# A change to a kernel

A Trainium2 kernel in raw Bass for eight cores. Each change is traced through the code before it is run; then its result is given, and at the end why.

## The inputs

From the reference program:

~~~python
kernel_name = 'mk_seq_postln_d1_jaxref_2048_2bb85c'
def setup_inputs(seed: int = 0):
    np.random.seed(seed)
    _w = jnp.asarray
    def _L0_attn_setup():
        import jax, jax.numpy as jnp
        import numpy as np
        DIM = 2048
        B, T = (8, 2048)
        def _layernorm(x, g, b, eps=1e-05):
            m = jnp.mean(x, axis=-1, keepdims=True)
            v = jnp.mean(jnp.square(x - m), axis=-1, keepdims=True)
            return (x - m) / jnp.sqrt(v + eps) * g + b
        def _shift(x):
            return jnp.pad(x[:, :-1, :], ((0, 0), (1, 0), (0, 0)))
        key = jax.random.key(seed)
        ks = jax.random.split(key, 16)
        d = DIM
        s = 0.02
        inp = {'x': jax.random.normal(ks[0], (B, T, d), dtype=jnp.float32), 'ln1_g': jnp.ones((d,), jnp.float32), 'ln1_b': jnp.zeros((d,), jnp.float32), 'ln2_g': jnp.ones((d,), jnp.float32), 'ln2_b': jnp.zeros((d,), jnp.float32), 'tm_w': jnp.zeros((d,), jnp.float32), 'tm_u': jnp.zeros((d,), jnp.float32), 'tm_mu_r': jax.random.uniform(ks[1], (d,), jnp.float32), 'tm_mu_k': jax.random.uniform(ks[2], (d,), jnp.float32), 'tm_mu_v': jax.random.uniform(ks[3], (d,), jnp.float32), 'tm_Wr': jax.random.normal(ks[4], (d, d), jnp.float32) * s, 'tm_Wk': jax.random.normal(ks[5], (d, d), jnp.float32) * s, 'tm_Wv': jax.random.normal(ks[6], (d, d), jnp.float32) * s, 'tm_Wout': jax.random.normal(ks[7], (d, d), jnp.float32) * s, 'cm_mu_r': jax.random.uniform(ks[8], (d,), jnp.float32), 'cm_mu_k': jax.random.uniform(ks[9], (d,), jnp.float32), 'cm_Wr': jax.random.normal(ks[10], (d, d), jnp.float32) * s, 'cm_Wk': jax.random.normal(ks[11], (d, d), jnp.float32) * s, 'cm_Wv': jax.random.normal(ks[12], (d, d), jnp.float32) * s}
        return inp
    _L0_attn_in = _L0_attn_setup()
    def _L0_ffn_setup():
        import jax, jax.numpy as jnp
        import numpy as np
        B, S, D_IN, D_OUT = (4, 2048, 2048, 2048)
        EPS = 1e-10
        key = jax.random.key(seed)
        kx, kw, kb = jax.random.split(key, 3)
        x = jax.random.normal(kx, (B, S, D_IN), dtype=jnp.float32)
        weight = jax.random.normal(kw, (D_OUT, D_IN), dtype=jnp.float32) * 0.02
        bias = jax.random.normal(kb, (D_OUT,), dtype=jnp.float32) * 0.02
        return {'x': x, 'weight': weight, 'bias': bias}
    _L0_ffn_in = _L0_ffn_setup()
    _d = {
        "L0_attn_x": _L0_attn_in["x"],
        "L0_attn_ln1_g": _L0_attn_in["ln1_g"],
        "L0_attn_ln1_b": _L0_attn_in["ln1_b"],
        "L0_attn_ln2_g": _L0_attn_in["ln2_g"],
        "L0_attn_ln2_b": _L0_attn_in["ln2_b"],
        "L0_attn_tm_w": _L0_attn_in["tm_w"],
        "L0_attn_tm_u": _L0_attn_in["tm_u"],
        "L0_attn_tm_mu_r": _L0_attn_in["tm_mu_r"],
        "L0_attn_tm_mu_k": _L0_attn_in["tm_mu_k"],
        "L0_attn_tm_mu_v": _L0_attn_in["tm_mu_v"],
        "L0_attn_tm_Wr": _L0_attn_in["tm_Wr"],
        "L0_attn_tm_Wk": _L0_attn_in["tm_Wk"],
        "L0_attn_tm_Wv": _L0_attn_in["tm_Wv"],
        "L0_attn_tm_Wout": _L0_attn_in["tm_Wout"],
        "L0_attn_cm_mu_r": _L0_attn_in["cm_mu_r"],
        "L0_attn_cm_mu_k": _L0_attn_in["cm_mu_k"],
        "L0_attn_cm_Wr": _L0_attn_in["cm_Wr"],
        "L0_attn_cm_Wk": _L0_attn_in["cm_Wk"],
        "L0_attn_cm_Wv": _L0_attn_in["cm_Wv"],
        "L0_ffn_weight": _L0_ffn_in["weight"],
        "L0_ffn_bias": _L0_ffn_in["bias"],
    }
    _x0 = _d["L0_attn_x"]
    _d["L0_attn_x"] = jax.random.normal(jax.random.fold_in(jax.random.key(seed), 1), (4, 2048, 2048), dtype=_x0.dtype)
    del _x0
    return _d
~~~

## The kernel

This version passes the check below. Parts that the changes do not touch are left out, as marked.

~~~python
import math
import numpy as np
import concourse.bass as bass
import concourse.mybir as mybir
from concourse.bass_utils import run_bass_kernel_spmd
F32 = mybir.dt.float32
BF16 = mybir.dt.bfloat16
FP8 = mybir.dt.float8e4
AF = mybir.ActivationFunctionType
ALU = mybir.AluOpType
AX = mybir.AxisListType
D = 2048
CH = 16
SL = 16
W = 342
T = 3 * W
XP = 344
# ... lines 18 to 24 stand in the diff
V_G1, V_B1, V_G2, V_B2, V_U, V_MU, V_CMU, V_FB, V_MASK = 0, 1, 2, 3, 4, 5, 8, 10, 11
def _f32(x):
    return np.float32(x)
def unit_order():
    order = [(w, s, b) for b in range(3) for w in "rkv" for s in range(HEAD)]
    order += [(w, s, b) for s in range(HEAD, SL) for w in "rkv" for b in range(3)]
    order += [("o", s, b) for b in range(3) for s in range(SL)]
    order += [("ck", s, b) for b in range(3) for s in range(SL)]
    for s in range(SL - TAIL):
        for w in ("cr", "cv"):
            order += [(w, s, b) for b in range(3)]
    order += [(w, s, b) for b in range(3) for s in range(SL - TAIL, SL) for w in ("cr", "cv")]
    order += [("f8", s, b) for b in range(3) for s in range(SL)]
# ... lines 38 to 48 stand in the diff
        else:
            dve += 1
            counts[key] = dve
    return counts
EV = eviction_counts()
MPOS = {"k": 0, "v": 1, "r": 2}
def load_key(w, s, b):
    return (w, s // 2) if w == "f8" else (w, s)
def load_plan():
    keys, last_unit = [], {}
    for i, unit in enumerate(ORDER):
        key = load_key(*unit)
        if key not in keys:
# ... lines 62 to 64 left out
    rkv = ring1 + [16, 17] + [ring1[i % 7] for i in range(48 - EARLY)]
    freed = rkv[41:48]
# ... lines 67 to 69 left out
    for i, key in enumerate(keys):
        if key[0] in "rkv":
            slots.append(rkv[i])
        elif key[0] in ("o", "ck"):
            slots.append(by_o[key[1]])
        elif key == ("f8", 7):
# ... lines 76 to 80 left out
    for i, key in enumerate(keys):
# ... lines 82 to 87 left out
LOADS, SLOT, LANDED, FREE_AT = load_plan()
LOAD = {key: i for i, key in enumerate(LOADS)}
def square_order():
    pairs = [(n, p) for n in (3, 4, 5) for p in range(8)]
    pairs += [(6 + b, s // 2 - 1) for s in range(2, SL - TAIL, 2) for b in range(3)]
    for b in range(3):
        pairs += [(6 + b, s // 2 - 1) for s in range(SL - TAIL, SL) if s % 2 == 0] + [(6 + b, 7)]
    return pairs + [(n, p) for n in (9, 10, 11) for p in range(8)]
SQUARES = square_order()
SQI = {pair: i for i, pair in enumerate(SQUARES)}
# ... lines 98 to 100 left out
def lo_of(stage, b):
    if b:
        return 0
    return 1 if stage in ("r", "k", "v", "o") else 2
def build_program():
    nc = bass.Bass("TRN2", target_bir_lowering=False)
    xB = nc.dram_tensor("xB", [3, 128, CH, XP], F32, kind="ExternalInput").ap()
    wt = {w: nc.dram_tensor(f"wt_{w}", [SL, 128, CH, 128], F32, kind="ExternalInput").ap()
          for w in ("r", "k", "v", "o", "ck", "cr", "cv")}
    wtf = nc.dram_tensor("wt_ffn", [SL, 128, CH, 128], F32, kind="ExternalInput").ap()
    vec_d = nc.dram_tensor("vecs", [128, 12, CH], F32, kind="ExternalInput").ap()
    outB = nc.dram_tensor("outB", [3, 128, CH, XP], F32, kind="ExternalOutput").ap()
    x1s = nc.dram_tensor("x1s", [3, 128, CH, XP], F32, kind="Internal").ap()
    wts = nc.dram_tensor("wts", [SL // 2, 128, 2, CH, 128], FP8, kind="Internal").ap()
    B0 = (nc.sbuf_base + 31) // 32 * 32
    def at(name, shape, dtype, o):
        end = B0 + o + int(np.prod(shape[1:])) * mybir.dt.size(dtype)
        assert end <= nc.sbuf_top, (name, end)
        return nc.alloc_sbuf_tensor_at(name, shape, dtype, offset=B0 + o)
    mb = at("mb", [128, CH, T], BF16, 0)
    M = at("M", [128, 3, 3, CH, XP], BF16, 33024)
    za = at("za", [128, CH, XP], F32, 10816)
    zb = [at(f"zb{j}", [128, 8, XP], F32, 33024 + 11008 * (3 * j + 2)) for j in range(2)]
    X = at("X", [128, 3, 17, XP], F32, 33024)
    Xh = at("Xh", [128, 3, 17, 2 * XP], BF16, 33024)
    x4h = [at("x4a", [128, 3, 8, XP], F32, 103200), at("x4b", [128, 3, 8, XP], F32, 0)]
    GRID = 103456
    wsl = [at(f"wsl{j}", [128, CH, 128], BF16, GRID + 4096 * j) for j in range(16)]
    w8 = [at(f"w8_{j}", [128, 2, CH, 128], FP8, GRID + 4096 * j) for j in range(16)]
    RS = GRID + 14 * 4096
    r_t = at("r_t", [128, 3, XP], F32, RS + 3 * 1376)
# ... lines 132 to 138 stand in the diff
    o_ = XIN + 11264
# ... lines 140 to 146 stand in the diff
    al = at("al", [128, 2, 344], F32, o_); o_ += 2752
    be = at("be", [128, 2, 344], F32, o_); o_ += 2752
    ones = at("ones", [128, 128], F32, o_); o_ += 512
    vec = at("vec", [128, 12, CH], F32, o_); o_ += 768
    ush = at("ush", [128, CH], F32, o_); o_ += 64
    absacc = at("absacc", [128, 32], F32, o_); o_ += 128
    absacc1 = at("absacc1", [128, 1], F32, o_); o_ += 32
    theta = at("theta", [128, 1], F32, o_); o_ += 32
    scale_t = at("scale_t", [128, 1], F32, o_); o_ += 32
    S_at.append((o_, o_ + 2752))
    c1 = {}
    c2 = {}
    for n in ("mug", "ng", "mub", "nb"):
        c1[n] = at("c1" + n, [128, 3, CH], F32, o_); o_ += 192
        c2[n] = at("c2" + n, [128, 2, CH], F32, o_); o_ += 128
    zs1 = at("zs1", [128, CH, 2], F32, o_); o_ += 128
    gx1 = at("gx1", [128, CH], F32, o_); o_ += 64
    gx2 = at("gx2", [128, CH], F32, o_); o_ += 64
    zs = at("zs", [128, CH, 2], F32, o_); o_ += 128
    S = [at(f"S{i}", [128, 2, 344], F32, first) for i, (first, _) in enumerate(S_at)]
    S2 = [at(f"S2{i}", [128, 2, 344], F32, second) for i, (_, second) in enumerate(S_at)]
    ps = [nc.alloc_psum_tensor(f"ps{i}", [128, 512], F32) for i in range(8)]
    P_SUM, P_SQ = 6, 7
    def sem(name):
# ... lines 171 to 177 stand in the diff
    s_msq, s_var, s_rs, s_ab = sem("s_msq"), sem("s_var"), sem("s_rs"), sem("s_ab")
# ... lines 179 to 186 stand in the diff
    s_sq, s_fS, s_fQ, s_sf = sem("s_sq"), sem("s_fS"), sem("s_fQ"), sem("s_sf")
    s_x1s = [[sem(f"s_x1s{b}{g}") for g in range(4)] for b in range(3)]
    s_xo = [[sem(f"s_xo{b}{g}") for g in range(4)] for b in range(3)]
    s_x4 = [[sem(f"s_x4_{b}{g}") for g in range(4)] for b in range(3)]
    s_zs, s_halo = sem("s_zs"), sem("s_halo")
    s_a2, s_lk, s_lr, s_gx = sem("s_a2"), sem("s_lk"), sem("s_lr"), sem("s_gx")
# ... lines 193 to 199 stand in the diff
            return [(b, 1, 8 + 2 * s), (b, 1, 9 + 2 * s)]
        if 4 <= s < 12 and b < 2:
            return [(b + 1, 0, 2 * s - 8), (b + 1, 0, 2 * s - 7)]
        if s >= 12 and b < 2:
            return [(b + 1, 1, 2 * s - 24), (b + 1, 1, 2 * s - 23)]
        return []
# ... lines 206 to 215 stand in the diff
        return ps[U[key] % 6]
    def x4(b, s0, n):
        return x4h[s0 // 8][:, b, s0 % 8:s0 % 8 + n, :]
    def x4c(b, s):
        return x4h[s // 8][:, b, s % 8, :]
    def bcast(row, n, c0, c1_):
        return row[:, c0:c1_].unsqueeze(1).to_broadcast([128, n, c1_ - c0])
    def wait_sum(e, n):
        if n < 3:
            e.wait_ge(s_st1, 16 * n + 15)
        else:
            e.wait_ge(s_st, 2 * (n - 3) + 1)
    def wait_sq(e, n):
        if n < 3:
            e.wait_ge(s_st1, 16 * n + 16)
        else:
            e.wait_ge(s_st, 2 * (n - 3) + 2)
    def z_count(n):
        return 8 * (n + 1) if n < 3 else 24 + 4 * (n - 2)
    def ln_cols(n):
        if n < 3:
            return 0, 343
        b = n % 3
        return 1 + lo_of("o" if n < 6 else "f8", b), 343
# ... lines 240 to 249 stand in the diff
            if n == 2:
                e.wait_ge(s_l1, 48)
                e.wait_ge(s_zs1, 1)
            for g in range(8):
                e.dma_start(out=xz(n, 2 * g, 2), in_=xB[n, :, 2 * g:2 * g + 2, :]).then_inc(s_x[n][g], 16)
# ... lines 255 to 299 stand in the diff
                e.wait_ge(s_z, z_count(8 + b) + g + 1)
                e.dma_start(out=outB[b, :, 4 * g:4 * g + 4, :], in_=x4(b, 4 * g, 4)).then_inc(s_out[g], 16)
        for g in range(4):
            e.wait_ge(s_out[g], 48)
    def pool_prog(e):
        def load(i):
            w, s = LOADS[i][0], LOADS[i][1]
            if FREE_AT[i]:
                e.wait_ge(s_mm, FREE_AT[i])
            j = SLOT[i]
            if w == "o" and j < 7:
                e.wait_ge(s_mm, U[("r", 15, 2)] + 1)
            if w == "o" and j >= 14:
                e.wait_ge(s_ed, EV[("v", 15, 2)])
            if w == "f8":
                e.wait_ge(s_wts[0], 32 * (s + 1))
                e.wait_ge(s_wts[1], 32 * (s + 1))
                if j == 15:
                    e.wait_ge(s_ed, EV[("cv", 15, 2)])
# ... lines 319 to 321 left out
        e.wait_ge(s_x[0][4], 16)
# ... lines 323 to 326 left out
        for cst, mu, nj, gi, bi in ((c1, V_MU, 3, V_G1, V_B1), (c2, V_CMU, 2, V_G2, V_B2)):
            g_bc = vec[:, gi:gi + 1, :].to_broadcast([128, nj, CH])
            b_bc = vec[:, bi:bi + 1, :].to_broadcast([128, nj, CH])
            m_ap = vec[:, mu:mu + nj, :]
# ... lines 331 to 340 left out
        def fix(z, cst, j, out, gate, value, after, done_sem, f):
# ... lines 342 to 350 left out
            e.tensor_scalar(gx2[:, :], gx2[:, :], vec[:, V_MASK, 0:1], None, ALU.mult).then_inc(s_gx, 1)
            e.wait_ge(s_gx, f + 5)
            e.wait_ge(gate, value)
            e.tensor_add(out, gx1[:, :], gx2[:, :]).then_inc(done_sem, 1)
        e.wait_ge(s_zs1, 1)
        for j in range(3):
            fix(zs1, c1, j, M[:, MPOS["rkv"[j]], 0, :, 2], s_l1, 16 * (j + 1), (s_fix1, j), s_fix1, 5 * j)
        i = EARLY
        while LOADS[i] != ("ck", 0):
            load(i)
            i += 1
        e.wait_ge(s_z, z_count(3))
        e.tensor_copy(zs[:, :, :], X[:, 0, 1:17, 2:4]).then_inc(s_zs, 1)
        while LOADS[i] != ("ck", 12):
# ... lines 365 to 368 left out
        while LOADS[i][0] == "ck":
            load(i)
            i += 1
        fix(zs, c2, 1, Xh[:, 0, 0:16, 2], s_lr, 16, (s_fk, 1), s_fr, 20)
        while i < len(LOADS):
# ... lines 374 to 379 stand in the diff
                q = 8 * n + g
                e.wait_ge(s_x[n][g], 16)
                for c in range(2):
                    mm = e.matmul(ps[P_SUM][:, 0:343], ones[:, :], xz(n, 2 * g + c, 1)[:, 0, 0:343],
                                  start=(g == 0 and c == 0), stop=(g == 7 and c == 1))
                mm.then_inc(s_st1, 1)
                e.wait_ge(s_sq1, q + 1)
                for c in range(2):
                    mm = e.matmul(ps[P_SQ][:, 0:343], ones[:, :], sqt[:, q % 2, c, 0:343],
                                  start=(g == 0 and c == 0), stop=(g == 7 and c == 1))
                mm.then_inc(s_st1, 1)
        def ln_stats(n):
            c0, _ = ln_cols(n)
# ... lines 393 to 396 left out
            e.matmul(ps[P_SUM][:, c0:343], ones[:, :], S[S_SET[n]][:, 0, c0:343],
                     start=True, stop=True).then_inc(s_st, 1)
            e.wait_ge(s_sf, 2 * (n - 3) + 2)
            e.matmul(ps[P_SQ][:, c0:343], ones[:, :], S2[S_SET[n]][:, 0, c0:343],
                     start=True, stop=True).then_inc(s_st, 1)
        def unit(w, s, b):
            key = (w, s, b)
            u = U[key]
            if u >= 6:
                e.wait_ge(s_ea if ORDER[u - 6][0] in ON_ACT else s_ed, EV[ORDER[u - 6]])
            li = LOAD[load_key(w, s, b)]
            e.wait_ge(s_w[SLOT[li]], LANDED[li])
            lhs = w8[SLOT[li]][:, s % 2, :, :] if w == "f8" else wsl[SLOT[li]][:, :, :]
            lo = lo_of(w, b)
            c0, c1_ = W * b + lo, W * b + W
            first = s == 0
            if w == "o" and first:
                e.wait_ge(s_ed, EV[("v", 15, b)])
            if w == "cr" and first:
# ... lines 416 to 418 left out
            if w == "cv" and first:
                e.wait_ge(s_ea, EV[("ck", 15, b)])
            if w == "ck" and first and b == 0:
                e.wait_ge(s_fk, 1)
            for k in range(CH):
                if w in ("r", "k", "v") and first:
                    j = "rkv".index(w)
                    if b == 0 and k == 0:
                        e.wait_ge(s_fix1, j + 1)
                    elif b:
                        e.wait_ge(s_l1, 48 * b + 16 * j + k + 1)
                if w == "ck" and first and b:
                    e.wait_ge(s_lk, 16 * b + k + 1)
                if w == "f8" and first:
                    e.wait_ge(s_x3b, 16 * b + k + 1)
                if w in ("r", "k", "v"):
                    rhs = M[:, MPOS[w], b, k, lo:W]
                elif w in ("o", "ck"):
                    rhs = mb[:, k, c0:c1_]
                elif w == "cv":
                    rhs = Xh[:, b, k + 1, W + lo:2 * W]
                else:
                    rhs = Xh[:, b, k, lo:W]
                mm = e.matmul(bank(key)[:, lo:W], lhs[:, k, :], rhs,
# ... lines 443 to 456 stand in the diff
            if key == ("o", 3, 1):
                ln_stats(3)
            if key == ("o", 3, 2):
                ln_stats(4)
            if key == ("ck", 3, 0):
                ln_stats(5)
            if key == ("cr", SL - TAIL + 1, 1):
                ln_stats(6)
            if key == ("cr", SL - TAIL + 1, 2):
                ln_stats(7)
            if key == ("f8", 3, 0):
                ln_stats(8)
            if key == ("f8", 3, 1):
                ln_stats(9)
            if key == ("f8", 3, 2):
                ln_stats(10)
        ln_stats(11)
    def scalar_prog(e):
        def square1(n, g):
            q = 8 * n + g
            e.wait_ge(s_x[n][g], 16)
            if q >= 2:
                e.wait_ge(s_st1, 2 * (q - 1))
            e.activation(sqt[:, q % 2, :, 0:343], xz(n, 2 * g, 2)[:, :, 0:343],
                         AF.Square).then_inc(s_sq1, 1)
        def math_mean(n):
            c0, c1_ = ln_cols(n)
            wait_sum(e, n)
            if n >= 2:
                e.wait_ge(s_z, z_count(n - 2))
            e.activation(be[:, n % 2, c0:c1_], ps[P_SUM][:, c0:c1_], AF.Square).then_inc(s_msq, 1)
        def math_rstd(n):
            c0, c1_ = ln_cols(n)
            a = al[:, n % 2, c0:c1_]
            e.wait_ge(s_var, n + 1)
            e.activation(a, a, AF.Ln, bias=_f32(EPS_LN)).then_inc(s_ln, 1)
            e.wait_ge(s_ln, n + 1)
            e.activation(a, a, AF.Exp, bias=_f32(0.0), scale=_f32(-0.5)).then_inc(s_rs, 1)
# ... lines 495 to 497 left out
        def scaled1(n, j, k):
            m = 48 * n + 16 * j + k
            lo = lo_of("r", n)
# ... lines 501 to 503 left out
            e.activation(mix1(m)[:, lo:W], xz(n, k, 1)[:, 0, lo + 1:343], AF.Identity,
                         bias=vec[:, V_B1, k:k + 1], scale=c1["mug"][:, j, k:k + 1]).then_inc(s_a1, 1)
        def evict(w, s, b):
# ... lines 507 to 521 stand in the diff
                e.wait_ge(s_rl, i + 1)
                e.wait_ge(s_lr, 16 * b + s + 1)
                if b == 0 and s == 0:
# ... lines 525 to 533 stand in the diff
                dst = S2[S_SET[n]]
            else:
                f = FOLD[(n, p)]
                if f >= 2:
                    e.wait_ge(s_fQ, f - 1)
                dst = sqt[:, f % 2, :, :]
            e.activation(dst[:, :, 1 + lo:343], src, AF.Square).then_inc(s_sq, 1)
        def scaled2(b, j, k):
            m = MIXI[(b, j, k)]
            lo = lo_of("ck", b)
            e.wait_ge(s_z, z_count(2 + b) + k // 4 + 1)
            if m >= 4:
                bb, jj, kk = MIX[m - 4]
                e.wait_ge(s_lr if jj else s_lk, 16 * bb + kk + 1)
            e.activation(aT[:, m % 4, lo:W], X[:, b, k + 1, lo + 1:343], AF.Identity,
                         bias=vec[:, V_B2, k:k + 1],
                         scale=c2["mug"][:, j, k:k + 1]).then_inc(s_a2, 1)
        def x3(b, k):
# ... lines 552 to 560 stand in the diff
        math(0)
        e.wait_ge(s_con, 8)
        e.wait_ge(s_ones, 2)
        for n in range(3):
            for j in range(3):
                for k in range(16):
# ... lines 567 to 586 stand in the diff
                    p = s // 2
                    square(3 + b, p, X[:, b, 2 * p + 1:2 * p + 3, 1 + lo_of("o", b):343], ("o", s, b))
                if s % 4 == 3:
                    g = s // 4
                    e.dma_start(out=x1s[b, :, 4 * g:4 * g + 4, :],
                                in_=X[:, b, 4 * g + 1:4 * g + 5, :]).then_inc(s_x1s[b][g], 16)
# ... lines 593 to 602 left out
        for b in range(3):
            for s in range(SL):
                evict("ck", s, b)
                if b == 0 and s == 3:
# ... lines 607 to 618 stand in the diff
            for s in range(SL - TAIL, SL):
                evict("cr", s, b)
                if s % 2 == 0:
# ... lines 622 to 643 stand in the diff
            c0, c1_ = ln_cols(n)
            wait_sq(e, n)
            e.wait_ge(s_msq, n + 1)
            e.scalar_tensor_tensor(al[:, n % 2, c0:c1_], be[:, n % 2, c0:c1_], -1.0,
                                   ps[P_SQ][:, c0:c1_], ALU.mult, ALU.add).then_inc(s_var, 1)
        def math_shift(n):
            c0, c1_ = ln_cols(n)
            e.wait_ge(s_rs, n + 1)
            e.scalar_tensor_tensor(be[:, n % 2, c0:c1_], ps[P_SUM][:, c0:c1_], -1.0,
                                   al[:, n % 2, c0:c1_], ALU.mult, ALU.mult).then_inc(s_ab, 1)
# ... lines 654 to 665 stand in the diff
            m = 48 * n + 16 * j + k
            lo = lo_of("r", n)
            e.wait_ge(s_z, 8 * n + k // 2 + 1)
            e.wait_ge(s_a1, m + 1)
            e.scalar_tensor_tensor(
                M[:, MPOS["rkv"[j]], n, k, lo:W], xz(n, k, 1)[:, 0, lo:W],
                c1["ng"][:, j, k:k + 1], mix1(m)[:, lo:W], ALU.mult, ALU.add).then_inc(s_l1, 1)
        def evict_v(s, b):
            key = ("v", s, b)
            lo = lo_of("v", b)
# ... lines 676 to 699 stand in the diff
            lo = ln_cols(n)[0] - 1
            cc = slice(1 + lo, 343)
            sum_t, sq_t = S[S_SET[n]], S2[S_SET[n]]
            if p == 1:
                if n in S_PREV:
                    e.wait_ge(s_st, 2 * (S_PREV[n] - 2))
# ... lines 706 to 710 left out
            e.wait_ge(s_sq, SQI[(n, p)] + 1)
            e.tensor_add(sq_t[:, :, cc], sq_t[:, :, cc], sqt[:, f % 2, :, cc]).then_inc(s_fQ, 1)
        def fold_end(n):
            lo = ln_cols(n)[0] - 1
# ... lines 715 to 721 left out
        def evict_o(s, b):
            key = ("o", s, b)
            lo = lo_of("o", b)
            e.wait_ge(s_xo[b][s // 4], 16)
            e.wait_ge(s_mm, U[key] + 1)
            e.tensor_add(X[:, b, s + 1, 1 + lo:343], bank(key)[:, lo:W],
                         X[:, b, s + 1, 1 + lo:343]).then_inc(s_ed, 1)
        def fold2(b, p):
            lo = lo_of("o", b)
            if p >= 1:
                e.wait_ge(s_ed, EV[("o", 2 * p + 1, b)])
                fold(3 + b, p, X[:, b, 2 * p + 1:2 * p + 3, 1 + lo:343],
                     X[:, b, 2 * p - 1:2 * p + 1, 1 + lo:343])
        def z2(b, g):
            lo = lo_of("o", b)
            if b and g == 0:
                e.wait_ge(s_z, z_count(2 + b))
                for gg in range(4):
                    e.wait_ge(s_x1s[b][gg], 16)
                e.tensor_copy(X[:, b, 1:17, 0], X[:, b - 1, 1:17, 342]).then_inc(s_halo, 1)
            e.wait_ge(s_x1s[b][g], 16)
            e.wait_ge(s_sq, SQI[(3 + b, 7)] + 1)
            normalize(3 + b, z_count(2 + b) + g, X[:, b, 4 * g + 1:4 * g + 5, 1 + lo:343], 4)
        def lerp2(b, j, k):
            m = MIXI[(b, j, k)]
            lo = lo_of("ck", b)
# ... lines 748 to 750 left out
            if j == 0:
                e.wait_ge(s_mm, U[("o", 15, b)] + 1)
                dst = mb[:, k, W * b + lo:W * b + W]
            else:
# ... lines 755 to 758 left out
                dst = Xh[:, b, k, lo:W]
            e.scalar_tensor_tensor(dst, X[:, b, k + 1, lo:W], c2["ng"][:, j, k:k + 1],
                                   aT[:, m % 4, lo:W], ALU.mult,
                                   ALU.add).then_inc(s_lr if j else s_lk, 1)
        def preadd(i):
# ... lines 764 to 772 stand in the diff
            i = CVS.index(key)
            if i == 0:
                preadd(0)
            e.wait_ge(s_mm, U[key] + 1)
            e.wait_ge(s_ea, EV[("cr", s, b)])
            e.tensor_mul(tmp[:, i % 2, lo:W], bank(key)[:, lo:W], r_t[:, b, lo:W]).then_inc(s_t1, 1)
            if i + 1 < len(CVS):
                preadd(i + 1)
            e.wait_ge(s_pre, i + 1)
            e.wait_ge(s_t1, i + 1)
            e.tensor_add(x4c(b, s)[:, 1 + lo:343], x4c(b, s)[:, 1 + lo:343],
                         tmp[:, i % 2, lo:W]).then_inc(s_ed, 1)
# ... lines 785 to 807 stand in the diff
            for j in range(3):
                for k in range(16):
# ... lines 810 to 817 stand in the diff
                        math_shift(n + 1)
        for s in range(HEAD):
            evict_v(s, 2)
        t = 0
# ... lines 822 to 844 stand in the diff
                if s % 2 and s >= 3:
                    fold2(b, s // 2 - 1)
                if b and s == 4:
# ... lines 848 to 860 left out
        for b in range(2):
            for g in range(4):
                z2(1 + b, g)
            if b == 0:
                math(5)
# ... lines 866 to 878 stand in the diff
                evict_cv(s, b)
                if s % 2 == 0 and s >= 2:
                    fold4(6, "cv", b, s // 2 - 1)
        for b in range(3):
            for s in range(SL - TAIL, SL):
# ... lines 884 to 886 left out
                if b >= 1 and s == SL - TAIL:
                    math(5 + b)
                    z3(5 + b, b - 1, 0)
                if b >= 1 and s == SL - TAIL + 1:
                    z3(5 + b, b - 1, 1)
                    z3(5 + b, b - 1, 2)
                if b >= 1 and s == SL - 1:
                    z3(5 + b, b - 1, 3)
            fold4(6, "cv", b, 7)
            fold_end(6 + b)
# ... lines 897 to 903 stand in the diff
                    math(n)
                if s in (5, 7, 9, 11):
                    z3(n, (b + 2) % 3, s // 2 - 2)
# ... lines 907 to 914 stand in the diff
            sync_prog(e)
        @block.scalar
        def _(e):
            scalar_prog(e)
        @block.vector
        def _(e):
            vector_prog(e)
        @block.tensor
        def _(e):
            tensor_prog(e)
        @block.gpsimd
        def _(e):
            pool_prog(e)
    return nc
def _tile_w(w):
    w = np.asarray(w, dtype=np.float32)
    return np.ascontiguousarray(w.reshape(SL, 128, CH, 128).transpose(0, 3, 2, 1))
# ... lines 932 to 934 left out
def kernel(**inp):
    x = np.asarray(inp["L0_attn_x"], dtype=np.float32)
    names = {"r": "tm_Wr", "k": "tm_Wk", "v": "tm_Wv", "o": "tm_Wout",
             "ck": "cm_Wk", "cr": "cm_Wr", "cv": "cm_Wv"}
# ... lines 939 to 948 left out
    for c in range(8):
        b, half = c // 2, c % 2
        xt = np.zeros((T + 1, D), np.float32)
        if half == 0:
# ... lines 953 to 963 left out
    for c, r in enumerate(res.results):
        b, half = c // 2, c % 2
# ... lines 966 to 968 left out
~~~

## The check

Each version is built for the chip and then run in the instruction-level simulator with its race detector on. The run must end, and the outputs must be finite and agree with the reference within bounds. A version can fail by a data race, a semaphore race, a deadlock, NaN or inf, wrong values, a read of memory that it has not written, or a refusal by the build. The simulator fills memory that was never written with NaN and refuses most reads of bytes that still belong to an earlier tile.

## Change 1, to the kernel above

~~~diff
--- before.py
+++ after.py
@@ -18,7 +18,7 @@
 HEAD = 3
 EARLY = 3 * HEAD
 TAIL = 3
-FF1 = 20
+FF1 = 24
 C_SHIFT = float(-math.log(float(np.float32(1e-8))))
 EPS_LN = 1e-5
 FFN_EPS = 1e-10
@@ -38,11 +38,10 @@
     return order
 ORDER = unit_order()
 U = {key: i for i, key in enumerate(ORDER)}
-ON_ACT = ("r", "k", "ck", "cr")
+ON_ACT = ("r", "k", "ck", "cr", "f8")
 def eviction_counts():
-    head = [(w, s, b) for b in range(3) for s in range(HEAD) for w in "rkv"]
     act, dve, counts = 0, 0, {}
-    for key in head + ORDER[len(head):]:
+    for key in ORDER:
         if key[0] in ON_ACT:
             act += 1
             counts[key] = act
@@ -132,7 +131,7 @@
     s_t = at("s_t", [128, 3, XP], F32, RS)
     XIN = RS + 6 * 1376
     wsl += [at(f"wsl{16 + j}", [128, CH, 128], BF16, XIN + 4096 * j) for j in range(2)]
-    xp = at("xp", [128, 8, XP], F32, XIN)
+    xp = at("xp", [128, 5, XP], F32, XIN)
     ffst = at("ffst", [128, 2, 1024], F32, XIN)
     ffsc = at("ffsc", [128, 1024], FP8, XIN + 8192)
     w_t = at("w_t", [128, 2, 1024], FP8, XIN + 9216)
@@ -140,7 +139,8 @@
     aT_at = o_
     aT = at("aT", [128, 4, 344], F32, o_); o_ += 5504
     tmp = at("tmp", [128, 2, 344], F32, o_); o_ += 2752
-    sqt = at("sqt", [128, 2, 2, 344], F32, o_); o_ += 5504
+    sqt = at("sqt", [128, 2, 2, 344], F32, o_)
+    ffst2 = at("ffst2", [128, 2, 1024], F32, o_); o_ += 5504
     S_at = [(o_, o_ + 2752), (aT_at, aT_at + 2752)]
     aT2 = at("aT2", [128, 4, 344], F32, o_)
     o_ += 5504
@@ -171,7 +171,7 @@
         return nc.alloc_semaphore(name)
     s_vec, s_ones, s_con = sem("s_vec"), sem("s_ones"), sem("s_con")
     s_x = [[sem(f"s_x{n}{g}") for g in range(8)] for n in range(3)]
-    s_xp = [sem(f"s_xp{i}") for i in range(8)]
+    s_xp = [sem(f"s_xp{i}") for i in range(5)]
     s_w = [sem(f"s_w{i}") for i in range(18)]
     s_mm, s_ea, s_ed = sem("s_mm"), sem("s_ea"), sem("s_ed")
     s_sq1, s_st1, s_st = sem("s_sq1"), sem("s_st1"), sem("s_st")
@@ -179,8 +179,8 @@
     s_ln = sem("s_ln")
     s_y, s_z = sem("s_y"), sem("s_z")
     s_a1, s_l1, s_fix1, s_zs1 = sem("s_a1"), sem("s_l1"), sem("s_fix1"), sem("s_zs1")
-    s_v1 = sem("s_v1")
-    s_ff = [sem("s_ff0"), sem("s_ff1")]
+    s_v1, s_h1 = sem("s_v1"), sem("s_h1")
+    s_ff = [sem(f"s_ff{i}") for i in range(4)]
     s_abs, s_thm, s_th, s_scr = sem("s_abs"), sem("s_thm"), sem("s_th"), sem("s_scr")
     s_tern = sem("s_tern")
     s_wts = [sem("s_wts0"), sem("s_wts1")]
@@ -193,7 +193,7 @@
     s_fk, s_fr = sem("s_fk"), sem("s_fr")
     s_rl = sem("s_rl")
     s_t1, s_pre = sem("s_t1"), sem("s_pre")
-    s_x3b, s_x3f = sem("s_x3b"), sem("s_x3f")
+    s_x3b, s_x5, s_abt = sem("s_x3b"), sem("s_x5"), sem("s_abt")
     s_out = [sem(f"s_out{g}") for g in range(4)]
     def mix_step(b, s):
         if s < 4 and b:
@@ -206,10 +206,20 @@
     MIX = [(0, j, k) for j in range(2) for k in range(16)]
     MIX += [key for b in range(3) for s in range(SL) for key in mix_step(b, s)]
     MIXI = {key: i for i, key in enumerate(MIX)}
+    def ff(i):
+        return (ffst if i < 2 else ffst2)[:, i % 2, :]
+    def tern_buffer(t):
+        return t % 4 if t < FF1 else 2 + t % 2
+    def tern_landed(t):
+        if t < FF1:
+            return 16 * (8 + t // 4 + 1)
+        return 16 * (8 + FF1 // 4 + (t - FF1) // 2 + 1)
     def xz(n, k, size):
         if n == 1:
             return zb[k // 8][:, k % 8:k % 8 + size, :]
         return za[:, k:k + size, :]
+    def gate(s, b):
+        return s if s < HEAD else b
     def mix1(m):
         return (aT if m % 8 < 4 else aT2)[:, m % 4, :]
     def bank(key):
@@ -240,10 +250,10 @@
     CVS = [key for key in ORDER if key[0] == "cv"]
     def x1_load(e, i):
         _, s, b = CVS[i]
-        if i >= 8:
-            e.wait_ge(s_pre, i - 7)
+        if i >= 5:
+            e.wait_ge(s_pre, i - 4)
         e.wait_ge(s_x1s[b][s // 4], 16)
-        e.dma_start(out=xp[:, i % 8, :], in_=x1s[b, :, s, :]).then_inc(s_xp[i % 8], 16)
+        e.dma_start(out=xp[:, i % 5, :], in_=x1s[b, :, s, :]).then_inc(s_xp[i % 5], 16)
     def sync_prog(e):
         e.dma_start(out=vec[:, :, :], in_=vec_d).then_inc(s_vec, 16)
         for n in range(3):
@@ -255,45 +265,47 @@
         def half(h):
             return wtf[h // 2, :, 8 * (h % 2):8 * (h % 2) + 8, :]
         def ff_dst(i):
-            return ffst[:, i % 2, :].rearrange("p (a q) -> p a q", q=128)
+            return ff(i).rearrange("p (a q) -> p a q", q=128)
         e.wait_ge(s_mm, 9 * HEAD)
         for h in range(32):
-            if h >= 2:
-                e.wait_ge(s_abs, h - 1)
-            e.dma_start(out=ff_dst(h), in_=half(h)).then_inc(s_ff[h % 2], 16)
+            if h >= 4:
+                e.wait_ge(s_abs, h - 3)
+            e.dma_start(out=ff_dst(h % 4), in_=half(h)).then_inc(s_ff[h % 4], 16)
         e.wait_ge(s_abs, 32)
         def tern_load(t):
-            if t >= 2:
-                e.wait_ge(s_tern, t - 1)
-            e.dma_start(out=ff_dst(t), in_=half(t)).then_inc(s_ff[t % 2], 16)
+            if t < FF1:
+                if t >= 4:
+                    e.wait_ge(s_tern, t - 3)
+            else:
+                e.wait_ge(s_tern, max(FF1, t - 1))
+            j = tern_buffer(t)
+            e.dma_start(out=ff_dst(j), in_=half(t)).then_inc(s_ff[j], 16)
         def tern_store(t):
             e.wait_ge(s_tern, t + 1)
             e.dma_start(out=wts[t // 4, :, t // 2 % 2, 8 * (t % 2):8 * (t % 2) + 8, :],
                         in_=w_t[:, t % 2, :].rearrange("p (a q) -> p a q", q=128)
                         ).then_inc(s_wts[t % 2], 16)
-        tern_load(0)
-        tern_load(1)
+        for t in range(4):
+            tern_load(t)
         for t in range(FF1):
             tern_store(t)
-            tern_load(t + 2)
+            if t + 4 < FF1:
+                tern_load(t + 4)
         for b in range(3):
-            e.wait_ge(s_mm, U[("kvv"[b], 15, 2)] + 1)
+            e.wait_ge(s_mm, U[("o", 8, b - 1) if b else ("k", 15, 2)] + 1)
             for g in range(4):
                 e.dma_start(out=X[:, b, 4 * g + 1:4 * g + 5, :],
                             in_=xB[b, :, 4 * g:4 * g + 4, :]).then_inc(s_xo[b][g], 16)
+        for i in range(5):
+            x1_load(e, i)
+        e.wait_ge(s_st, 6)
+        tern_load(FF1)
+        tern_load(FF1 + 1)
         for t in range(FF1, 32):
             tern_store(t)
             if t + 2 < 32:
                 tern_load(t + 2)
-        for g in range(4):
-            e.wait_ge(s_mm, U[("ck", max(k for k in range(SL) if SLOT[LOAD[("ck", k)]] <= 7)
-                               if g < 2 else 15, 2)] + 1)
-            for b in range(3):
-                e.dma_start(out=x4(b, 4 * g, 4), in_=xB[b, :, 4 * g:4 * g + 4, :]).then_inc(s_x4[b][g], 16)
-            if g == 1:
-                for i in range(8):
-                    x1_load(e, i)
-        for i in range(8, 48):
+        for i in range(5, 48):
             x1_load(e, i)
         for b in range(3):
             for g in range(4):
@@ -374,6 +386,14 @@
             load(i)
             i += 1
     def tensor_prog(e):
+        def ln1_stats_folded():
+            for g in range(8):
+                e.wait_ge(s_h1, 2 * g + 1)
+                e.matmul(ps[P_SUM][:, 0:343], ones[:, :], tmp[:, g % 2, 0:343],
+                         start=(g == 0), stop=(g == 7)).then_inc(s_st1, 1)
+                e.wait_ge(s_h1, 2 * g + 2)
+                e.matmul(ps[P_SQ][:, 0:343], ones[:, :], sqt[:, g % 2, 0, 0:343],
+                         start=(g == 0), stop=(g == 7)).then_inc(s_st1, 1)
         def ln1_stats(n):
             e.wait_ge(s_ab, n)
             for g in range(8):
@@ -443,14 +463,14 @@
                               start=(k == 0), stop=(k == CH - 1))
             mm.then_inc(s_mm, 1)
         e.wait_ge(s_ones, 1)
-        ln1_stats(0)
+        ln1_stats_folded()
         ln1_stats(1)
         for i, key in enumerate(ORDER):
             unit(*key)
             if i == EARLY - 1:
                 ln1_stats(2)
-            if key == ("k", 9, 0):
-                e.wait_ge(s_abs, 33)
+            if key == ("r", 9, 0):
+                e.wait_ge(s_abt, 1)
                 e.wait_ge(s_ab, 3)
                 e.matmul(ps[P_SUM][:, 0:1], ones[:, :], absacc1[:, :],
                          start=True, stop=True).then_inc(s_thm, 1)
@@ -507,15 +527,27 @@
             key = (w, s, b)
             lo = lo_of(w, b)
             e.wait_ge(s_mm, U[key] + 1)
-            if w in ("r", "k") and s >= 1:
-                e.wait_ge(s_ed, EV[("v", s - 1, b)])
+            g = gate(s, b)
+            if w in ("r", "k") and s < HEAD:
+                if b:
+                    e.wait_ge(s_ed, EV[("v", s, b - 1)])
+            elif w in ("r", "k"):
+                e.wait_ge(s_ed, EV[("v", b, 2) if s == HEAD else ("v", s - 1, b)])
+            if w == "cr":
+                g = b
             if w == "cr" and s >= 1:
                 e.wait_ge(s_ed, EV[("cv", s - 1, b)])
             if w == "k":
-                e.activation(s_t[:, b, lo:W], bank(key)[:, lo:W], AF.Sigmoid,
+                e.activation(s_t[:, g, lo:W], bank(key)[:, lo:W], AF.Sigmoid,
                              bias=ush[:, s:s + 1]).then_inc(s_ea, 1)
+            elif w == "f8":
+                i = 16 * b + s
+                if i >= 4:
+                    e.wait_ge(s_x5, i - 3)
+                e.activation(aT[:, i % 4, lo:W], bank(key)[:, lo:W], AF.Identity,
+                             bias=vec[:, V_FB, s:s + 1], scale=scale_t[:, 0:1]).then_inc(s_ea, 1)
             elif w in ("r", "cr"):
-                e.activation(r_t[:, b, lo:W], bank(key)[:, lo:W], AF.Sigmoid).then_inc(s_ea, 1)
+                e.activation(r_t[:, g, lo:W], bank(key)[:, lo:W], AF.Sigmoid).then_inc(s_ea, 1)
             else:
                 i = U[key] - U[("ck", 0, 0)]
                 e.activation(tmp[:, i % 2, lo:W], bank(key)[:, lo:W], AF.Relu).then_inc(s_rl, 1)
@@ -525,9 +557,18 @@
                     e.wait_ge(s_zs, 1)
                 e.activation(Xh[:, b, s + 1, W + lo:2 * W], tmp[:, i % 2, lo:W],
                              AF.Square).then_inc(s_ea, 1)
+        def x4_load(b, g):
+            e.dma_start(out=x4(b, 4 * g, 4), in_=xB[b, :, 4 * g:4 * g + 4, :]).then_inc(s_x4[b][g], 16)
+        def absum(h):
+            j = h % 4
+            e.wait_ge(s_ff[j], 16 * (h // 4 + 1))
+            e.activation(ff(j), ff(j), AF.Abs, accum_out=absacc[:, h:h + 1]).then_inc(s_abs, 1)
         def square(n, p, src, last):
             lo = ln_cols(n)[0] - 1
-            e.wait_ge(s_ed, EV[last])
+            if last[0] == "f8":
+                e.wait_ge(s_x5, 16 * last[2] + last[1] + 1)
+            else:
+                e.wait_ge(s_ed, EV[last])
             if p == 0:
                 if n in S_PREV:
                     e.wait_ge(s_st, 2 * (S_PREV[n] - 2))
@@ -552,9 +593,6 @@
             lo = lo_of("f8", b)
             e.wait_ge(s_z, z_count(5 + b) + k // 4 + 1)
             e.activation(Xh[:, b, k, lo:W], x4c(b, k)[:, 1 + lo:343], AF.Copy).then_inc(s_x3b, 1)
-            e.wait_ge(s_x3b, 16 * b + k + 1)
-            e.activation(x4c(b, k)[:, 1 + lo:343], x4c(b, k)[:, 1 + lo:343], AF.Identity,
-                         bias=vec[:, V_FB, k:k + 1]).then_inc(s_x3f, 1)
         e.wait_ge(s_vec, 16)
         for g in range(8):
             square1(0, g)
@@ -567,20 +605,20 @@
                     scaled1(n, j, k)
                     if j == n and k % 2 and n < 2:
                         square1(n + 1, k // 2)
-                    if n and j == 0 and k % 4 == 2 and k // 4 < HEAD:
-                        evict("r", k // 4, n - 1)
-                        evict("k", k // 4, n - 1)
+                    if j and k % 4 == 3 and k // 4 < HEAD:
+                        evict("rk"[j - 1], k // 4, n)
                     if n < 2 and j == 2 and k == 3:
                         math_mean(n + 1)
                     if n < 2 and j == 2 and k == 7:
                         math_rstd(n + 1)
-        for s in range(HEAD):
-            evict("r", s, 2)
-            evict("k", s, 2)
+        h = 0
         for s in range(HEAD, SL):
             for w in "rk":
                 for b in range(3):
                     evict(w, s, b)
+                    if h < 32:
+                        absum(h)
+                        h += 1
         for b in range(3):
             for s in range(SL):
                 if s % 2:
@@ -607,12 +645,19 @@
                     math(5)
                 for key in mix_step(b, s):
                     scaled2(*key)
+                if b == 2 and s in (11, 12):
+                    for bb in range(3):
+                        x4_load(bb, s - 11)
+        for bb in range(3):
+            x4_load(bb, 2)
         def square3(b, s):
             lo = lo_of("cv", b)
             square(6 + b, s // 2, x4(b, s - 1, 2)[:, :, 1 + lo:343], ("cv", s, b))
         for s in range(SL - TAIL):
             for b in range(3):
                 evict("cr", s, b)
+                if s == 2:
+                    x4_load(b, 3)
                 if s % 2 == 0 and s >= 2:
                     square3(b, s - 1)
         for b in range(3):
@@ -622,22 +667,25 @@
                     square3(b, s - 1)
                 if b >= 1 and s == SL - TAIL + 1:
                     math(5 + b)
+                if b == 2:
+                    for k in range(4 * (s - SL + TAIL), 4 * (s - SL + TAIL + 1)):
+                        x3(0, k)
             square3(b, SL - 1)
-            if b >= 1:
-                for k in range(16):
-                    x3(b - 1, k)
+        for k in range(4 * TAIL, 16):
+            x3(0, k)
         def square5(b, s):
             lo = lo_of("f8", b)
             square(9 + b, s // 2, x4(b, s - 1, 2)[:, :, 1 + lo:343], ("f8", s, b))
         for b in range(3):
             for s in range(SL):
+                evict("f8", s, b)
                 if s % 2:
                     square5(b, s)
                 if s == 4:
                     math(8 + b)
-                if b == 0 and s >= 8:
-                    x3(2, 2 * (s - 8))
-                    x3(2, 2 * (s - 8) + 1)
+                if b == 0:
+                    for k in (2 * s % 16, 2 * s % 16 + 1):
+                        x3(1 if s < 8 else 2, k)
         math(11)
     def vector_prog(e):
         def math_var(n):
@@ -654,12 +702,17 @@
         def math(n):
             math_var(n)
             math_shift(n)
-        def normalize(n, q, src, size):
+        def scale_rows(n, src, size):
             c0, c1_ = ln_cols(n)
             e.wait_ge(s_ab, n + 1)
             e.tensor_mul(src, src, bcast(al[:, n % 2, :], size, c0, c1_)).then_inc(s_y, 1)
+        def shift_rows(n, q, src, size):
+            c0, c1_ = ln_cols(n)
             e.wait_ge(s_y, q + 1)
             e.tensor_add(src, src, bcast(be[:, n % 2, :], size, c0, c1_)).then_inc(s_z, 1)
+        def normalize(n, q, src, size):
+            scale_rows(n, src, size)
+            shift_rows(n, q, src, size)
         def z1(n, g):
             normalize(n, 8 * n + g, xz(n, 2 * g, 2)[:, :, 0:343], 2)
         def lerp1(n, j, k):
@@ -676,24 +729,22 @@
             i = EV[key] - 1
             e.wait_ge(s_mm, U[key] + 1)
             e.wait_ge(s_ea, max(EV[("k", s, b)], EV[("r", s, b)]))
-            e.tensor_mul(tmp[:, i % 2, lo:W], bank(key)[:, lo:W], s_t[:, b, lo:W]).then_inc(s_v1, 1)
+            g = gate(s, b)
+            e.tensor_mul(tmp[:, i % 2, lo:W], bank(key)[:, lo:W], s_t[:, g, lo:W]).then_inc(s_v1, 1)
             e.wait_ge(s_v1, i + 1)
             e.tensor_mul(mb[:, s, W * b + lo:W * b + W], tmp[:, i % 2, lo:W],
-                         r_t[:, b, lo:W]).then_inc(s_ed, 1)
-        def absum(h):
-            e.wait_ge(s_ff[h % 2], 16 * (h // 2 + 1))
-            e.reduce_sum(absacc[:, h:h + 1], ffst[:, h % 2, :], AX.X,
-                         apply_absolute_value=True).then_inc(s_abs, 1)
+                         r_t[:, g, lo:W]).then_inc(s_ed, 1)
         def tern(t):
-            e.wait_ge(s_ff[t % 2], 16 * (16 + t // 2 + 1))
+            j = tern_buffer(t)
+            e.wait_ge(s_ff[j], tern_landed(t))
             if t >= 2:
                 e.wait_ge(s_wts[t % 2], 16 * (t // 2))
             if t >= 1:
                 e.wait_ge(s_tern, t)
-            e.tensor_scalar(ffsc[:, :], ffst[:, t % 2, :], -1.0, theta[:, 0:1],
+            e.tensor_scalar(ffsc[:, :], ff(j), -1.0, theta[:, 0:1],
                             ALU.mult, ALU.is_gt, saturate=False).then_inc(s_scr, 1)
             e.wait_ge(s_scr, t + 1)
-            e.scalar_tensor_tensor(w_t[:, t % 2, :], ffst[:, t % 2, :], theta[:, 0:1], ffsc[:, :],
+            e.scalar_tensor_tensor(w_t[:, t % 2, :], ff(j), theta[:, 0:1], ffsc[:, :],
                                    ALU.is_gt, ALU.subtract, saturate=False).then_inc(s_tern, 1)
         def fold(n, p, cur, prev):
             f = FOLD[(n, p)]
@@ -764,9 +815,9 @@
             _, s, b = CVS[i]
             lo = lo_of("cv", b)
             e.wait_ge(s_x4[b][s // 4], 16)
-            e.wait_ge(s_xp[i % 8], 16 * (i // 8 + 1))
+            e.wait_ge(s_xp[i % 5], 16 * (i // 5 + 1))
             e.tensor_add(x4c(b, s)[:, 1 + lo:343], x4c(b, s)[:, 1 + lo:343],
-                         xp[:, i % 8, 1 + lo:343]).then_inc(s_pre, 1)
+                         xp[:, i % 5, 1 + lo:343]).then_inc(s_pre, 1)
         def evict_cv(s, b):
             key = ("cv", s, b)
             lo = lo_of("cv", b)
@@ -785,23 +836,34 @@
         def fold4(n, w, b, p):
             lo = lo_of(w, b)
             if p >= 1:
-                e.wait_ge(s_ed, EV[(w, 2 * p + 1, b)])
+                if w == "f8":
+                    e.wait_ge(s_x5, 16 * b + 2 * p + 2)
+                else:
+                    e.wait_ge(s_ed, EV[(w, 2 * p + 1, b)])
                 fold(n + b, p, x4(b, 2 * p, 2)[:, :, 1 + lo:343], x4(b, 2 * p - 2, 2)[:, :, 1 + lo:343])
         def z3(n, b, g):
             lo = lo_of("f8", b)
             e.wait_ge(s_sq, SQI[(n, 7)] + 1)
             normalize(n, z_count(n - 1) + g, x4(b, 4 * g, 4)[:, :, 1 + lo:343], 4)
-        def evict_f8(s, b):
-            key = ("f8", s, b)
+        def add_f8(s, b):
+            i = 16 * b + s
             lo = lo_of("f8", b)
-            e.wait_ge(s_mm, U[key] + 1)
-            e.wait_ge(s_x3f, 16 * b + s + 1)
-            e.scalar_tensor_tensor(x4c(b, s)[:, 1 + lo:343], bank(key)[:, lo:W], scale_t[:, 0:1],
-                                   x4c(b, s)[:, 1 + lo:343], ALU.mult, ALU.add).then_inc(s_ed, 1)
+            e.wait_ge(s_ea, EV[("f8", s, b)])
+            e.tensor_add(x4c(b, s)[:, 1 + lo:343], x4c(b, s)[:, 1 + lo:343],
+                         aT[:, i % 4, lo:W]).then_inc(s_x5, 1)
         e.memset(ones[:, :], 1.0 / 2048.0).then_inc(s_ones, 1)
         e.wait_ge(s_vec, 16)
         e.tensor_scalar_add(ush[:, :], vec[:, V_U, :], C_SHIFT).then_inc(s_ones, 1)
         e.wait_ge(s_con, 8)
+        for g in range(8):
+            e.wait_ge(s_x[0][g], 16)
+            if g >= 2:
+                e.wait_ge(s_st1, 2 * (g - 2) + 1)
+            e.tensor_add(tmp[:, g % 2, 0:343], xz(0, 2 * g, 1)[:, 0, 0:343],
+                         xz(0, 2 * g + 1, 1)[:, 0, 0:343]).then_inc(s_h1, 1)
+            e.wait_ge(s_sq1, g + 1)
+            e.tensor_add(sqt[:, g % 2, 0, 0:343], sqt[:, g % 2, 0, 0:343],
+                         sqt[:, g % 2, 1, 0:343]).then_inc(s_h1, 1)
         math(0)
         for n in range(3):
             z1(n, 0)
@@ -810,8 +872,8 @@
                     if j == 0 and k % 2 == 0 and k < 14:
                         z1(n, k // 2 + 1)
                     lerp1(n, j, k)
-                    if n and j == 0 and k % 4 == 3 and k // 4 < HEAD:
-                        evict_v(k // 4, n - 1)
+                    if n and j == 0 and k in (3, 5, 7):
+                        evict_v((k - 3) // 2, n - 1)
                     if n < 2 and j == 2 and k == 5:
                         math_var(n + 1)
                     if n < 2 and j == 2 and k == 11:
@@ -822,23 +884,21 @@
         for s in range(HEAD, SL):
             for b in range(3):
                 evict_v(s, b)
-                if s < 9:
-                    for h in range(6 * (s - 3) + 2 * b, min(6 * (s - 3) + 2 * b + 2, 32)):
-                        absum(h)
-                if s == 8 and b == 2:
+                if s >= 9:
+                    for _ in range(2 if b == 0 and s < 12 else 1):
+                        tern(t)
+                        t += 1
+                if s == 8 and b == 0:
                     e.wait_ge(s_abs, 32)
                     e.reduce_sum(absacc1[:, :], absacc[:, :], AX.X,
-                                 apply_absolute_value=False).then_inc(s_abs, 1)
-                if s == 9 and b == 0:
+                                 apply_absolute_value=False).then_inc(s_abt, 1)
+                if s == 8 and b == 2:
                     e.wait_ge(s_thm, 1)
                     e.tensor_scalar_mul(scale_t[:, :], ps[P_SUM][:, 0:1], 1.0 / 2048.0).then_inc(s_th, 1)
                     e.wait_ge(s_th, 1)
                     e.tensor_scalar(theta[:, :], scale_t[:, :], 0.5, 0.5 * FFN_EPS,
                                     ALU.mult, ALU.add).then_inc(s_th, 1)
                     e.wait_ge(s_th, 2)
-                if s >= 9 and t < FF1:
-                    tern(t)
-                    t += 1
         for b in range(3):
             for s in range(SL):
                 evict_o(s, b)
@@ -866,13 +926,10 @@
             for s in range(4, SL):
                 for key in mix_step(b, s):
                     lerp2(*key)
-                if b == 1 and s == 11:
-                    for t in range(FF1, FF1 + 6):
-                        tern(t)
             for s in range(4):
                 for key in mix_step(b + 1, s):
                     lerp2(*key)
-        for t in range(FF1 + 6, 32):
+        for t in range(FF1, 32):
             tern(t)
         for s in range(SL - TAIL):
             for b in range(3):
@@ -897,7 +954,7 @@
         for b in range(3):
             n = 8 + b
             for s in range(SL):
-                evict_f8(s, b)
+                add_f8(s, b)
                 if s % 2 and s >= 3:
                     fold4(9, "f8", b, s // 2 - 1)
                 if s == 4:
@@ -907,8 +964,13 @@
             fold4(9, "f8", b, 7)
             fold_end(9 + b)
         math(11)
-        for g in range(4):
-            z3(11, 2, g)
+        e.wait_ge(s_sq, SQI[(11, 7)] + 1)
+        lo = lo_of("f8", 2)
+        for g in range(5):
+            if g < 4:
+                scale_rows(11, x4(2, 4 * g, 4)[:, :, 1 + lo:343], 4)
+            if g > 0:
+                shift_rows(11, z_count(10) + g - 1, x4(2, 4 * g - 4, 4)[:, :, 1 + lo:343], 4)
     with nc.Block() as block:
         @block.sync
         def _(e):
~~~

### Trace

**Step 1, the diff in order.**
- `FF1` goes from 20 to 24. `f8` joins `ON_ACT`, and `eviction_counts` counts in plain `ORDER`.
- `xp` shrinks from 8 to 5 rows, with `s_xp` to match. `ffst2` is laid over `sqt` and what follows it.
- `s_h1`, `s_x5`, `s_abt` and four `s_ff` are created; `s_x3f` goes.
- `ff`, `tern_buffer`, `tern_landed` and `gate` are added. `x1_load` wraps at 5.
- Sync: four-deep FFN loads, reordered `xp` and tern loads, x4 loads removed.
- Tensor: `ln1_stats_folded` replaces `ln1_stats(0)`; the theta matmul moves to `("r", 9, 0)`.
- Scalar: `evict` uses `gate` rows and handles `f8`; `x4_load` and `absum` arrive; the early r/k evictions move to the same `n`; x3 is respread.
- Vector: `normalize` is split, `absum` removed, terns respaced, `add_f8` replaces `evict_f8`, a pre-add for n = 0 is added, and the tail is pipelined.

**Step 2, ffst2 bytes.** `sqt` holds 5504 bytes and `ffst2` needs 8192, so it also covers the first 2688 bytes of `S[0]`/`aT2`. Can an FFN load land there while LN1 still uses them? The first load follows `e.wait_ge(s_mm, 9 * HEAD)`, that is 27. The first b = 2 units wait on `s_l1` up to 48·2+32+16 = 144, so every LN1 lerp, and every `aT2` read, is over. For the later terns, `e.wait_ge(s_st, 6)` puts the loads after `ln_stats(5)`. The o phase writes `sqt` only after `s_xo`, which sync issues after `tern_store(23)`. These orders hold.

**Step 3, FFN semaphores.** Buffer j receives h = j, j+4, ..., eight loads, so `16 * (h // 4 + 1)` ends at 128. Tern t = 0 waits 16·9 = 144; t = 23 waits 16·14 = 224. For t = 24, in buffer 2, the value is 16·15 = 240, its fifteenth load. Reuse: t = 26 waits `s_tern` 25, so tern 24 is done. Vector runs 4 terns for each of s = 9, 10, 11 and 3 for each of s = 12..15, 24 in all, equal to `FF1`. The counts agree.

**Step 4, xp over ffst.** Five rows take 6880 bytes from `XIN`, across ffst buffers 0 and 1 and short of `ffsc` at +8192. `x1_load(0..4)` follows `tern_store(23)`, so ffst has no reader left, and later terns use buffers 2 and 3 only.

**Step 5, folded LN1 statistics.** For g = 0, vector adds rows into `tmp[0]`, `s_h1` becomes 1, and PE reads it. Then `s_sq1` 1 lets vector add the squares in place, `s_h1` becomes 2, and PE reads row 0. At g = 2 vector waits `s_st1` ≥ 1, PE's sum of g = 0. Scalar's q = 2 square waits `s_st1` ≥ 2, the squares matmul of g = 0. Per g there are two `s_st1` increments, 16 in all, which `wait_sum` and `wait_sq` expect. Nothing blocks here.

**Step 6, early r/k evictions on scalar.** The lines inside loops over n, j, k that matter here, of which only the second is changed, are:
`if j == n and k % 2 and n < 2: square1(n + 1, k // 2)`
`if j and k % 4 == 3 and k // 4 < HEAD: evict("rk"[j - 1], k // 4, n)`
The eviction was formerly for `n - 1`, at j = 0. Does the unit being evicted depend on anything scalar issues later?

For n = 0, at j = 1, k = 3 scalar waits for unit ("r",0,0), `s_mm` ≥ 1. PE reaches unit 0 after `ln1_stats_folded` and `ln1_stats(1)`. The latter needs `s_sq1` up to 16. Scalar issued squares 0..7 at the start and those of n = 1 at n = 0, j = 0, k = 1..15. All 16 precede the eviction. The lerps for j = 0 also have their scaled rows already. This trip can proceed.

For n = 1, the squares of n = 2 are issued at j = 1:
- k = 1: `square1(2, 0)`, `s_sq1` becomes 17.
- k = 3: `square1(2, 1)`, `s_sq1` becomes 18; then, same k, `evict("r", 0, 1)`.

The eviction begins with `e.wait_ge(s_mm, U[key] + 1)`. `unit_order` puts b outermost in the head, nine units for b = 0, so `U[("r",0,1)]` = 9 and the wait is for `s_mm` ≥ 10.

**Step 7, what PE does before unit 9.** The loop is `unit(*key)` followed by `if i == EARLY - 1: ln1_stats(2)`. `EARLY` is 3·3 = 9, so after i = 8 PE enters `ln1_stats(2)` before unit 9. There q = 16 + g, and each g has `e.wait_ge(s_sq1, q + 1)`:
- g = 0 waits 17: available.
- g = 1 waits 18: available.
- g = 2 waits 19: this needs `square1(2, 2)`, issued by scalar at n = 1, j = 1, k = 5.

Scalar is still at k = 3, waiting for `s_mm` 10. Only `square1` increments `s_sq1` in the printed code, and only PE's units increment `s_mm`. `s_mm` stands at 9 at most. Scalar waits for PE and PE waits for scalar; neither can leave.

Could order within a queue rescue it? The wait sits on scalar's own stream, and the Trainium skill's PSUM page calls the ScalarE queue strict FIFO, so the k = 5 square cannot pass the blocked eviction. On PE only LDWEIGHTS may be pulled ahead, per the TensorE page; matmuls stay in program order, so unit 9 cannot pass `ln1_stats(2)`.

Were old placements free of this? Formerly n = 1 evicted b = 0 units at j = 0, which lie before `ln1_stats(2)`, and b = 1 units were evicted at n = 2, after all 24 squares. The move to `n` is what creates the cycle.

**Step 8, remaining places, briefly.**
- `gate`: head units use row s, later ones row b. `evict` at s = HEAD waits `("v", b, 2)`, the last reader of that row, and for b ≥ 1 in the head waits `("v", s, b-1)`. Closed.
- Theta: 30 absums fall in s = 3..7 and two in s = 8, before `s_abs` 32 is needed. For its bank, PE's `("r", 9, 0)` needs the eviction of ("k",8,0), and the `s_abt` wait behind it needs vector's eviction of ("v",8,0), an earlier unit. No cycle.
- `aT[:, i % 4]` for f8: from i = 4 scalar waits `s_x5` ≥ i-3, so the add of i-4 is done.
- `x4_load(b, 0)` and `(b, 1)` after ck 11 and 12 of b = 2 write over wsl 0..7; which ck weights use those slots is in lines left out.

**Step 9, weighing.** The cycle in steps 6 and 7 depends on no timing: it is met in the LN1 head on every schedule, before any place left open in step 8. The forecast is that scalar stops at `evict("r", 0, 1)` and PE at `s_sq1` ≥ 19, and the run never ends.

Verdict before the run: it deadlocks (chance of passing: 3 in 100).

### Result

The version deadlocked.

~~~text
DeadlockException: Deadlock detected!
simulate(): machine quiescent with 5 timeline(s) still parked — deadlock:
  Core 0: ACT waits for PE, PE waits for ACT.
  Core 0: ACT is stuck at I-800 (EventSemaphore, just before kernel.py:550): s_mm (Sem150) is 9 and must be >= 10. PE I-5620 (Matmult, kernel.py:462) would add 1, but comes 66 instructions after I-5554, where PE is stuck; 374 more instructions would add to it.
  Core 0: PE is stuck at I-5554 (EventSemaphore, just before kernel.py:408): s_sq1 (Sem153) is 18 and must be >= 19. ACT I-811 (Activation, kernel.py:500) would add 1, but comes 11 instructions after I-800, where ACT is stuck; 5 more instructions would add to it.
  Core 0: DVE is stuck at I-2925 (EventSemaphore, just before kernel.py:723): s_a1 (Sem163) is 68 and must be >= 69. ACT I-805 (Activation, kernel.py:524) would add 1, but comes 5 instructions after I-800, where ACT is stuck; 75 more instructions would add to it.
  Core 0: PL is stuck at I-12637 (EventSemaphore, just before kernel.py:333): s_mm (Sem150) is 9 and must be >= 19. PE I-5620 (Matmult, kernel.py:462) would add 1, but comes 66 instructions after I-5554, where PE is stuck; 374 more instructions would add to it.
  Core 0: SP is stuck at I-154 (EventSemaphore, just before kernel.py:273): s_mm (Sem150) is 9 and must be >= 27. PE I-5620 (Matmult, kernel.py:462) would add 1, but comes 66 instructions after I-5554, where PE is stuck; 374 more instructions would add to it.
~~~

## Trying a fix

Steps 6 and 7 found this fault. ACT at `s_mm` 9, needing 10, is `evict("r", 0, 1)`; PE at `s_sq1` 18, needing 19, is `ln1_stats(2)` at g = 2. DVE, PL and SP only follow. A repair must issue all eight squares of n = 2 before that eviction.

~~~diff
--- before.py
+++ after.py
@@ -604,5 +604,5 @@
                 for k in range(16):
                     scaled1(n, j, k)
-                    if j == n and k % 2 and n < 2:
+                    if j == 0 and k % 2 and n < 2:
                         square1(n + 1, k // 2)
                     if j and k % 4 == 3 and k // 4 < HEAD:
~~~

All `square1(2, g)` now come at n = 1, j = 0. Their loads need `s_l1` 48 and `s_zs1`, their `s_st1` waits reach 44, and PE gets there through units 0 to 8, whose inputs, and the evictions they wait for, belong to n = 0. So the cycle opens. `sqt` keeps its guards and no count changes. The risk is a hidden second fault: the f8 evictions now write `aT`, which shares bytes with `S[1]`, and `S_SET` and the ck slots are left out. Chance of passing: 72 in 100.

The patched version passed the check.

The run confirms that moving the n = 2 squares to j = 0 cures the cycle, without touching the early evictions; the patched version was not run on a chip. It gives up spreading those squares over j = 1: scalar now waits for `s_x[2][0]`, and so for `s_l1` 48, at n = 1, j = 0, k = 1. Issuing all eight squares before that eviction is not the only repair: the cycle would also open if PE ran `ln1_stats(2)` after unit 11, behind the three r units that scalar evicts at n = 1, j = 1. That order was not run. The feared `aT` and `S[1]` overlap raised nothing here. The hunks passed together; none was proven alone.

## Why change 1 failed

The deciding rule comes from the code's waits plus the in-order queues of the Trainium skill's PSUM and TensorE pages: an increment that stands behind a wait in its own stream cannot help to satisfy that wait. A chip would hang too, since neither count can ever arrive. Before the change, n = 1 evicted b = 0 units alone, which precede `ln1_stats(2)`, and b = 1 units waited until n = 2, after all 24 squares.

The trace in hindsight. Steps 6 and 7 decided it, and they hold. Step 8 left open which ck weights occupy wsl 0 to 7 under `x4_load`, because those lines are left out. The deadlock does not settle that; the patched version keeps those loads and passed in the simulator.

To carry over. When an eviction moves earlier in one engine's stream, list what the matmul engine must do before that unit, including statistics matmuls set between units, and check that every increment those need from the evicting engine, directly or through another engine, is issued ahead of the eviction in its stream.
